# A change to a kernel

A Trainium2 kernel in Tile for eight cores. Each change is traced through the code before it is run; then its result is given, and at the end why.

## The inputs

From the reference program:

~~~python
kernel_name = 'mk_adaln_d1_jaxref_r8_b2aa2c'
~~~

The reference program's inputs, by name, type and shape, before any split over the cores:

~~~text
L0_attn_x: bfloat16 [32, 256, 128]
L0_attn_W_qkv: bfloat16 [3072, 128]
L0_attn_b_qkv: bfloat16 [3072]
L0_attn_W_o: bfloat16 [128, 1024]
L0_attn_b_o: bfloat16 [128]
L0_ffn_gate_weight: bfloat16 [32, 128]
L0_ffn_gate_bias: bfloat16 [32]
L0_ffn_w_gate: bfloat16 [32, 128, 64]
L0_ffn_w_up: bfloat16 [32, 128, 64]
L0_ffn_w_down: bfloat16 [32, 64, 128]
L0_ffn_shared_w_gate: bfloat16 [128, 64]
L0_ffn_shared_w_up: bfloat16 [128, 64]
L0_ffn_shared_w_down: bfloat16 [64, 128]
L0_ffn_anchor_w_gate: bfloat16 [16, 128, 32]
L0_ffn_anchor_w_up: bfloat16 [16, 128, 32]
L0_ffn_anchor_w_down: bfloat16 [16, 32, 128]
L0_c: bfloat16 [32, 128]
L0_wmod: bfloat16 [128, 768]
~~~

## The kernel

This version passes the check below. Parts that the changes do not touch are left out, as marked.

~~~python
from contextlib import ExitStack
from concourse import mybir
from concourse.kernels.custom_comms.mesh import tile_mesh_allgather_device
F32 = mybir.dt.float32
BF16 = mybir.dt.bfloat16
ACT = mybir.ActivationFunctionType
ALU = mybir.AluOpType
AX = mybir.AxisListType
NEG = -1.0e30
def input_shard_spec():
    ax = ("core_a", "core_b", "hbm")
    return {"L0_attn_x": (ax, None, None), "L0_c": (ax, None)}
def kernel(tc, ins, outs):
    nc = tc.nc
    x, out = ins["L0_attn_x"], outs[0]
    rg = [list(range(8))]
    V, A, G = nc.vector, nc.scalar, nc.gpsimd
    def mm(o, lhsT, rhs, start, stop):
        nc.tensor.matmul(o, lhsT=lhsT, rhs=rhs, start=start, stop=stop, skip_group_check=True)
    es = ExitStack()
    with es:
        cp = es.enter_context(tc.sbuf_pool(name="const", bufs=1))
        wk = es.enter_context(tc.sbuf_pool(name="work", bufs=2))
        pt = es.enter_context(tc.sbuf_pool(name="pt", bufs=4))
        def ct(shape, dt, name):
            return cp.tile(shape, dt, name=name)
        X = ct([128, 8, 128], BF16, "X")
        xv = x.rearrange("b (p k) d -> p b (k d)", k=2)
        Xv = X[:].rearrange("p (b k) d -> p b (k d)", k=2)
        c4 = ct([4, 128], BF16, "c4")
        nc.scalar.dma_start(out=c4[:], in_=ins["L0_c"][:, :])
        A.preload_act_table_set("natural_log_exp_and_others")
# ... lines 33 to 36 left out
        wsrc = ins["L0_attn_W_qkv"].rearrange("(j p c) D -> p j (c D)", p=128, c=3)
# ... lines 38 to 42 left out
        cwB = ct([128, 20, 1024], BF16, "cwB")
        brow = cwB[0:1, 0:3].rearrange("o a b -> o (a b)")
# ... lines 45 to 53 left out
        nc.sync.dma_start(
            out=gb16[:],
            in_=ins["L0_ffn_gate_bias"].rearrange("(o e) -> o e", o=1).to_broadcast([128, 32]),
        )
        ones = ct([128, 128], BF16, "ones")
        V.memset(ones[:], 1.0)
        ident = ct([128, 128], BF16, "ident")
        G.memset(ident[:], 1.0)
        G.affine_select(
            out=ident[:], in_=ident[:], pattern=[[1, 128]], compare_op=ALU.is_equal,
            fill=0.0, base=0, channel_multiplier=-1,
        )
        eps1 = ct([128, 1], F32, "eps1")
        V.memset(eps1[:], 1e-5)
        eps2 = ct([128, 1], F32, "eps2")
        V.memset(eps2[:], 1.1920929e-07)
        mhalf = ct([128, 4], F32, "mhalf")
        V.memset(mhalf[:], -0.5)
        one = ct([128, 1], F32, "one")
        V.memset(one[:], 1.0)
        mean = ct([128, 128], BF16, "mean")
        V.memset(mean[:], 1.0 / 128)
        maskM = ct([128, 4, 128], BF16, "maskM")
        G.memset(maskM[:], 0.0)
        G.affine_select(
            out=maskM[:], in_=maskM[:], pattern=[[0, 4], [1, 128]], compare_op=ALU.is_ge,
            fill=NEG, base=0, channel_multiplier=-1,
        )
        WqT = ct([128, 8, 128], BF16, "WqT")
        WkT = ct([128, 8, 128], BF16, "WkT")
        WvT = ct([128, 8, 128], BF16, "WvT")
        wvf = WvT[:].rearrange("p a b -> p (a b)")
        WoTb = ct([128, 4, 8, 128], BF16, "WoTb")
        bcol = ct([128, 8], BF16, "bcol")
        bv = ct([128, 1024], BF16, "bv")
        G.memset(bv[:], 0.0)
        sel = ct([128, 128], BF16, "sel")
        V.memset(sel[:], 0.0)
        V.memset(sel[0:1, :], 1.0)
        mod = ct([128, 6, 4], F32, "mod")
        gaB = ct([128, 4, 128], BF16, "gaB")
        bob = ct([1, 4, 128], BF16, "bob")
        dgb = ct([128, 4, 128], BF16, "dgb")
        gwT = ct([128, 32], BF16, "gwT")
        nT = ct([128, 1024], BF16, "nT")
        qes = ExitStack()
        qkp = qes.enter_context(tc.sbuf_pool(name="qkp", bufs=1))
        qT = qkp.tile([128, 8, 1024], BF16, name="qT")
        kT = qkp.tile([128, 8, 1024], BF16, name="kT")
        X1 = ct([128, 8, 128], F32, "X1")
        h2T = ct([128, 1024], BF16, "h2T")
        cwT = ct([48, 1024], BF16, "cwT")
        outS = ct([128, 8, 128], BF16, "outS")
        cwd = nc.dram_tensor("cwd", [48, 1024], BF16)
        wg = ct([128, 42 * 64], BF16, "wg")
        wu = ct([128, 42 * 64], BF16, "wu")
        wd = ct([128, 21, 128], BF16, "wd")
        mps = es.enter_context(tc.psum_pool(name="mps", bufs=2))
        mcur = [mps]
        es2 = ExitStack()
        vps = es2.enter_context(tc.psum_pool(name="vps", bufs=1))
        def mtile(shape, dt, name="m"):
            return mcur[0].tile(shape, dt, name=name, tag="m")
        def rsqrt_act(o, i, scale, eps):
            A.activation(o, i, ACT.Ln, bias=eps, scale=scale)
            A.activation(o, o, ACT.Exp, scale=-0.5)
        scT = ct([128, 2, 4], BF16, "scT")
        def warm(n):
            ps = vps.tile([128, 4, 128], F32, name="vp")
            for _ in range(n):
                mm(ps[:], ones[:], ones[:].unsqueeze(1).to_broadcast([128, 4, 128]), True, True)
        def mod_a():
            cps = mtile([128, 4], BF16)
            nc.tensor.transpose(cps[:], c4[:], ident[0:4, 0:4])
            sg = wk.tile([128, 4], F32, name="sg")
            A.activation(sg[:], cps[:], ACT.Exp, scale=-1.0)
            V.tensor_scalar(sg[:], sg[:], 1.0, None, ALU.add)
            V.reciprocal(sg[:], sg[:])
            scf = wk.tile([128, 4], F32, name="scf")
            V.tensor_tensor(scf[:], sg[:], cps[:], ALU.mult)
            V.tensor_copy(scT[:, 0], scf[:])
            V.tensor_tensor(scT[:, 1], scf[:], scT[:, 0], ALU.subtract)
        def mod_b():
            mp = mtile([128, 6, 4], F32)
            for j in range(6):
                for v in range(2):
                    mm(mp[:, j], wmod[:, j * 128:(j + 1) * 128], scT[:, v], j == 0 and v == 0, v == 1)
            V.tensor_copy(mod[:], mp[:])
            cv = mod[:].rearrange("p (a c) b -> p a c b", a=2)[:, :, 1]
            V.tensor_scalar(cv, cv, 1.0, None, ALU.add)
        woT = ct([128, 8, 128], BF16, "woT")
        def wo_gate(b):
            G.tensor_tensor(bob[:, b], borow[:], gaB[0:1, b], ALU.mult)
# ... lines 147 to 152 stand in the diff
            V.tensor_scalar(sgn[:], gv, 0.0, 2.0, ALU.is_ge, ALU.mult)
# ... lines 154 to 182 stand in the diff
                V.bn_stats(st[:, k], X[:, 2 * b + k])
# ... lines 184 to 218 stand in the diff
            tp = mtile([128, 4, 128], BF16)
            for j in range(4):
                nc.tensor.transpose(tp[:, j], Wn[:, 4 * g + j, c * 128:(c + 1) * 128], ident[:])
            dst = W[:, 4 * g:4 * g + 4]
            if eng is A:
                A.copy(dst, tp[:])
            else:
                eng.tensor_copy(dst, tp[:])
        def bias_prep():
            tp = mtile([128, 8], BF16)
# ... lines 229 to 279 stand in the diff
                sm = d["sm"] = pt.tile([128, 8], F32, name="sm")
                P0 = d["P0"] = pt.tile([128, 4, 256], BF16, name="P0")
                for i in range(4):
                    A.activation(P0[:, i].rearrange("p (a q) -> p a q", a=2), d["sA"][:, 0:2, i], ACT.Exp,
                                 bias=d["nA"][:, i:i + 1], accum_out=sm[:, i:i + 1])
            else:
                sm = d["sm"]
                P1 = d["P1"] = pt.tile([128, 4, 128], BF16, name="P1")
                for i in range(4):
                    A.activation(P1[:, i], d["sB"][:, i], ACT.Exp, bias=d["nB"][:, i:i + 1],
                                 accum_out=sm[:, 4 + i:5 + i])
        def values(u):
            b, g, par = units[u]
            vp = vps.tile([128, 2, 256], F32, name="vp")
            vc = (2 * g + par) * 256
            t0 = b * 256
            for _ in range(1 if u < 13 else 3):
                mm(vp[:], ones[:], ones[:].unsqueeze(1).to_broadcast([128, 4, 128]), True, True)
            mm(vp[:], sel[:], bv[:, vc:vc + 256].unsqueeze(1).to_broadcast([128, 2, 256]), True, False)
            for k in range(2):
                mm(vp[:, k], nT[:, t0 + k * 128:t0 + k * 128 + 128], wvf[:, vc:vc + 256], False, True)
            st_[u]["vp"] = vp
        def vscale(u):
            d = st_[u]
            r = pt.tile([128, 8], F32, name="r")
            V.reciprocal(r[:], d["sm"][:])
            Vs = pt.tile([128, 8, 64], BF16, name="Vs")
            V.tensor_tensor(Vs[:], d["vp"][:].rearrange("p k (i d) -> p (k i) d", d=64),
# ... lines 308 to 314 stand in the diff
            zp = mtile([128, 2, 256], F32)
            for par, uu in ((0, u - 1), (1, u)):
                P = slice(par * 64, par * 64 + 64)
                d = st_[uu]
                for j in range(2):
# ... lines 320 to 331 stand in the diff
                mm(yp[:, k], ident[:], X[:, 2 * b + k], k == 0, False)
# ... lines 333 to 341 stand in the diff
            for k in range(2):
# ... lines 343 to 379 stand in the diff
            V.tensor_tensor(scf, s[:], gb16[:].unsqueeze(1).to_broadcast([128, 4, 32]), ALU.add)
            m8 = wk.tile([128, 4, 4, 8], F32, name="m8")
            for k in range(4):
# ... lines 383 to 394 stand in the diff
            V.tensor_tensor(pen[:], gs[:, :, 0:4], gm[:, :, 1:2].to_broadcast([128, 4, 4]), ALU.is_ge)
            V.tensor_scalar(pen[:], pen[:], -1.0, 1.0e30, ALU.add, ALU.mult)
            msk = wk.tile([128, 4, 4, 8], F32, name="msk")
            mskf = msk[:].rearrange("p k a b -> p k (a b)")
# ... lines 399 to 431 stand in the diff
            for m0 in range(0, 16, 4):
# ... lines 433 to 438 stand in the diff
                                  in_=av[e].unsqueeze(0).to_broadcast([32, 4, 512]))
        def moe_weights():
            V.tensor_copy(wg[0:1, 0:1], nT[0:1, 0:1])
            V.tensor_copy(wu[0:1, 0:1], nT[0:1, 0:1])
            V.tensor_copy(wd[0:1, 0:16, 0:1], nT[0:1, 0:16].unsqueeze(2))
            for t, n in ((wg, "gate"), (wu, "up")):
                nc.sync.dma_start(out=t[:, 0:2048].rearrange("h (e i) -> h e i", i=64),
                                  in_=ins["L0_ffn_w_" + n].rearrange("e h i -> h e i"))
                nc.sync.dma_start(out=t[:, 2048:2560].rearrange("h (e i) -> h e i", i=32),
                                  in_=ins["L0_ffn_anchor_w_" + n].rearrange("e h i -> h e i"))
                nc.sync.dma_start(out=t[:, 2560:2624], in_=ins["L0_ffn_shared_w_" + n][:, :])
            nc.sync.dma_start(out=wd[:, 0:16],
                              in_=ins["L0_ffn_w_down"].rearrange("(m e) i h -> (e i) m h", e=2))
# ... lines 452 to 489 stand in the diff
            warm(3)
            qk(0, 0, 0)
            qk(0, 0, 1)
            qk(0, 1, 0)
            qk(0, 1, 1)
            mcur[0] = mps
        spA = es2.enter_context(tc.psum_pool(name="spA", bufs=2, reuse_waits="tile"))
        spB = es2.enter_context(tc.psum_pool(name="spB", bufs=1, reuse_waits="tile"))
# ... lines 498 to 555 stand in the diff
            tile_mesh_allgather_device(tc, every[c][:], mine, "R p f -> S p R f", replica_groups=rg)
            for r in range(8):
                nc.sync.dma_start(
                    out=out[4 * r + 2 * c:4 * r + 2 * c + 2].rearrange("b (p k) d -> p b (k d)", k=2),
                    in_=every[c][:, r].rearrange("p (b a) -> p b a", b=2))
        lw = es.enter_context(tc.sbuf_pool(name="lw", bufs=6, reuse_waits="tile"))
        with tc.psum_pool(name="gup", bufs=2, reuse_waits="tile") as gp, tc.psum_pool(
                name="uup", bufs=3, reuse_waits="tile") as up, tc.psum_pool(
# ... lines 564 to 623 stand in the diff
~~~

## The check

Each version is built for the chip and then run in the instruction-level simulator with its race detector on. The run must end, and the outputs must be finite and agree with the reference within bounds. A version can fail by a data race, a semaphore race, a deadlock, NaN or inf, wrong values, a read of memory that it has not written, or a refusal by the build. The simulator fills memory that was never written with NaN and refuses most reads of bytes that still belong to an earlier tile. Tile gives a tile its slot at its first write; tiles of one tag take their slots in the order in which the code first writes them, while other ready work may be reordered; a deadlock over slots is found when the kernel is built.

## Change 1, to the kernel above

~~~diff
--- before.py
+++ after.py
@@ -147,6 +147,7 @@
             V.tensor_tensor(WoTb[:, b], woT[:],
                             gaB[:, b].unsqueeze(1).to_broadcast([128, 8, 128]), ALU.mult)
         def gates():
+            yield ("V", .6, "")
             gv = mod[:].rearrange("p (a c) b -> p a c b", a=2)[:, :, 2]
             gc = ct([128, 2, 4], F32, "gc")
             sgn = ct([128, 2, 4], F32, "sgn")
@@ -154,29 +155,35 @@
             V.tensor_scalar(sgn[:], sgn[:], -1.0, None, ALU.add)
             V.tensor_tensor(gc[:], gv, sgn[:], ALU.mult)
             V.scalar_tensor_tensor(gc[:], gc[:], 0.25, sgn[:], ALU.max, ALU.mult)
+            yield ("G", 3.0, "")
             dga = ct([128, 4, 128], BF16, "dga")
             for b in range(4):
                 G.tensor_scalar(dga[:, b], ident[:], gc[:, 0, b:b + 1], 1.0, ALU.mult, ALU.mult)
-            yield
-            yield
-            yield 2
+            for b in range(4):
+                G.tensor_scalar(dgb[:, b], ident[:], gc[:, 1, b:b + 1], 1.0, ALU.mult, ALU.mult)
+            yield ("P", .27, "a")
             gp = mtile([128, 4, 128], F32)
             mm(gp[:], ones[:], dga[:], True, True)
+            yield ("A", .48, "f")
             A.copy(gaB[:], gp[:])
-            for b in range(4):
-                G.tensor_scalar(dgb[:, b], ident[:], gc[:, 1, b:b + 1], 1.0, ALU.mult, ALU.mult)
-            yield 2
+            yield ("P", .55, "a")
             tp = mtile([128, 8, 128], BF16)
             for j in range(8):
                 nc.tensor.transpose(tp[:, j], Won[:, j * 128:(j + 1) * 128], ident[:])
+            yield ("A", .9, "f")
             A.copy(woT[:], tp[:])
-            yield
-            wo_gate(0)
+            yield ("P", .05, "a")
             tp = mtile([128, 32], BF16)
             nc.tensor.transpose(tp[:], gwn[:], ident[0:32, 0:32])
+            yield ("V", .1, "f")
             V.tensor_copy(gwT[:], tp[:])
+            for b in range(4):
+                yield ("V", .62, "")
+                wo_gate(b)
         def ln1(b):
             late = b >= 2
+            E = G if late else V
+            yield ("V", .6, "")
             st = wk.tile([128, 2, 6], F32, name="st")
             mv = wk.tile([128, 2, 2], F32, name="mv")
             for k in range(2):
@@ -184,35 +191,35 @@
             for k in range(2):
                 V.bn_aggr(mv[:, k], st[:, k])
             rs = wk.tile([128, 2], F32, name="rs")
+            xh = wk.tile([128, 2, 128], BF16, name="xh")
+            yield ("G" if late else "V", 2.6 if late else 1.1, "")
             if late:
                 G.tensor_scalar(rs[:], mv[:, :, 1], 1e-5, 1.0, ALU.add, ALU.mult)
                 G.tensor_tensor(rs[:], rs[:], mhalf[:, 0:2], ALU.pow)
             else:
                 rsqrt_act(rs[:], mv[:, :, 1], 1.0, eps1[:])
-            xh = wk.tile([128, 2, 128], BF16, name="xh")
-            for k in range(2):
-                (G if late else V).tensor_scalar(xh[:, k], X[:, 2 * b + k], mv[:, k, 0:1], rs[:, k:k + 1],
-                                                 ALU.subtract, ALU.mult)
-            yield
-            if late:
-                yield
-                yield 2
+            for k in range(2):
+                E.tensor_scalar(xh[:, k], X[:, 2 * b + k], mv[:, k, 0:1], rs[:, k:k + 1],
+                                ALU.subtract, ALU.mult)
+            yield ("P", .14, "a")
             tp = mtile([128, 2, 128], BF16)
             for k in range(2):
                 nc.tensor.transpose(tp[:, k], xh[:, k], ident[:])
             hT = wk.tile([128, 256], BF16, name="hT")
             hq = wk.tile([128, 256], BF16, name="hq")
+            yield ("V", .32, "f")
             V.tensor_scalar(hT[:], tp[:].rearrange("p k t -> p (k t)"), mod[:, 1, b:b + 1], mod[:, 0, b:b + 1],
                             ALU.mult, ALU.add)
-            (G if late else V).tensor_tensor(hq[:], hT[:], hT[:], ALU.mult)
-            yield
-            if late:
-                yield 2
+            yield ("G", .65, "") if late else ("V", .2, "")
+            E.tensor_tensor(hq[:], hT[:], hT[:], ALU.mult)
+            yield ("P", .14, "a")
             sq = mtile([128, 256], F32)
             mm(sq[:], mean[:], hq[:], True, True)
             rr = wk.tile([128, 256], F32, name="rr")
+            yield ("A", .8, "f")
             rsqrt_act(rr[:], sq[:], 1.0, eps2[:])
-            (G if late else V).tensor_tensor(
+            yield ("G", .65, "") if late else ("V", .34, "")
+            E.tensor_tensor(
                 nT[:, b * 256:b * 256 + 256].rearrange("f (p k) -> f k p", k=2),
                 hT[:].rearrange("f (k p) -> f k p", k=2), rr[:].rearrange("f (k p) -> f k p", k=2), ALU.mult)
         def w_prep(c, W, g, eng):
@@ -229,51 +236,64 @@
             nc.tensor.transpose(tp[:], b8[:].rearrange("j (p c) -> j c p", c=3)[:, 1], ident[0:8, 0:8])
             V.tensor_copy(bcol[:], tp[:])
         def wv_prep(g):
+            yield ("P", .27, "a")
             tp = mtile([128, 4, 128], BF16)
             for j in range(4):
                 nc.tensor.transpose(tp[:, j], Wn[:, 4 * g + j, 256:384], ident[:])
+            yield ("V", .33, "f")
             wv = wvf.rearrange("p (g par j d) -> p g par j d", g=2, par=2, j=4)
             tv = tp[:].rearrange("p j (par d) -> p par j d", par=2)
             V.tensor_copy(wv[:, g], tv)
             bsrc = brow.rearrange("o (g j par d c) -> o g c par j d", g=2, j=4, par=2, c=3)
             bdst = bv[0:1, :].rearrange("o (g par j d) -> o g par j d", g=2, par=2, j=4)
             G.tensor_copy(bdst[:, g], bsrc[:, g, 2])
-        def qk(b, jj, c):
-            tsl = slice(b * 256, b * 256 + 256)
-            W, dst = ((WqT, qT), (WkT, kT))[c]
+        def qk_mm(b, jj, c):
+            W = (WqT, WkT)[c]
             ps = mtile([128, 2, 256], F32)
             for i in range(2):
-                mm(ps[:, i], W[:, 2 * jj + i], nT[:, tsl], True, True)
-            d = dst[:, 2 * jj:2 * jj + 2, tsl]
+                mm(ps[:, i], W[:, 2 * jj + i], nT[:, b * 256:b * 256 + 256], True, True)
+            return ps
+        def qk_ev(b, jj, c, ps):
+            d = (qT, kT)[c][:, 2 * jj:2 * jj + 2, b * 256:b * 256 + 256]
             if c == 0:
                 A.copy(d, ps[:])
             else:
                 V.tensor_tensor(d, ps[:], bcol[:, 2 * jj:2 * jj + 2].unsqueeze(2).to_broadcast([128, 2, 256]),
                                 ALU.add)
+        def qk(b, jj, c):
+            qk_ev(b, jj, c, qk_mm(b, jj, c))
         units = [(b, g, par) for b in range(4) for g in range(2) for par in range(2)]
         st_ = {}
         def scores(u, half):
+            smm(u, half)
+            smax(u, half)
+        def smax(u, half):
+            d = st_[u]
+            if half == 0:
+                V.tensor_reduce(d["nA"][:], d["sA"][:].rearrange("p a i q -> p i a q"), AX.XY, ALU.max,
+                                negate=True)
+            else:
+                V.tensor_reduce(d["nB"][:], d["sB"][:], AX.X, ALU.max, negate=True)
+        def smm(u, half):
             b, g, par = units[u]
             P = slice(par * 64, par * 64 + 64)
             t0 = b * 256
             d = st_.setdefault(u, {})
             if half == 0:
                 sp = d["sA"] = spA.tile([128, 2, 4, 128], F32, name="sA")
-                nm = d["nA"] = pt.tile([128, 4], F32, name="nA")
+                d["nA"] = pt.tile([128, 4], F32, name="nA")
                 mm(sp[:, 0], ident[:], maskM[:], True, False)
                 for i in range(4):
                     k0 = kT[P, 4 * g + i, t0:t0 + 128]
                     mm(sp[:, 0, i], k0, qT[P, 4 * g + i, t0:t0 + 128], False, True)
                     mm(sp[:, 1, i], k0, qT[P, 4 * g + i, t0 + 128:t0 + 256], i == 0, True)
-                V.tensor_reduce(nm[:], sp[:].rearrange("p a i q -> p i a q"), AX.XY, ALU.max, negate=True)
             else:
                 sp = d["sB"] = spB.tile([128, 4, 128], F32, name="sB")
-                nm = d["nB"] = pt.tile([128, 4], F32, name="nB")
+                d["nB"] = pt.tile([128, 4], F32, name="nB")
                 mm(sp[:], ident[:], maskM[:], True, False)
                 for i in range(4):
                     mm(sp[:, i], kT[P, 4 * g + i, t0 + 128:t0 + 256], qT[P, 4 * g + i, t0 + 128:t0 + 256],
                        False, True)
-                V.tensor_reduce(nm[:], sp[:], AX.X, ALU.max, negate=True)
         def exps(u, half):
             d = st_[u]
             if half == 0:
@@ -308,7 +328,7 @@
                             r[:].unsqueeze(2).to_broadcast([128, 8, 64]), ALU.mult)
             d["Vs"] = Vs
         zts = {}
-        def zstep(u, ih, eng):
+        def zmm(u, ih):
             b, g, _ = units[u]
             if b not in zts:
                 zts[b] = wk.tile([128, 8, 256], BF16, name="zT")
@@ -320,12 +340,16 @@
                     i = 2 * ih + j
                     mm(zp[P, j], d["Vs"][:, i], d["P0"][:, i], j == 0, False)
                     mm(zp[P, j, 128:256], d["Vs"][:, 4 + i], d["P1"][:, i], False, True)
+            return zp
+        def zev(u, ih, zp, eng):
+            b, g, _ = units[u]
             j0 = 4 * g + 2 * ih
             if eng is A:
                 A.copy(zts[b][:, j0:j0 + 2], zp[:])
             else:
                 V.tensor_copy(zts[b][:, j0:j0 + 2], zp[:])
         def outproj(b):
+            yield ("P", 1.75, "a")
             zT = zts[b]
             yp = mtile([128, 2, 128], F32)
             for k in range(2):
@@ -333,9 +357,9 @@
                 mm(yp[:, k], ones[0:1, :], bob[:, b], False, False)
                 for j in range(8):
                     mm(yp[:, k], zT[:, j].rearrange("f (p k) -> f k p", k=2)[:, k], WoTb[:, b, j], False, j == 7)
-            yield 3
+            yield ("A", .27, "f")
             A.copy(X1[:, 2 * b:2 * b + 2], yp[:])
-            yield 1
+            yield ("V", .65, "")
             src = X1[:, 2 * b:2 * b + 2]
             st = wk.tile([128, 2, 6], F32, name="st2")
             mv = wk.tile([128, 2, 2], F32, name="mv2")
@@ -343,37 +367,40 @@
                 V.bn_stats(st[:, k], src[:, k])
                 V.bn_aggr(mv[:, k], st[:, k])
             rs = wk.tile([128, 2], F32, name="rs2")
+            yield ("G", .9, "")
             G.tensor_scalar(rs[:], mv[:, :, 1], 1e-5, 1.0, ALU.add, ALU.mult)
             G.tensor_tensor(rs[:], rs[:], mhalf[:, 0:2], ALU.pow)
-            yield 2
+            yield ("V", .5, "")
             xh = wk.tile([128, 2, 128], BF16, name="xh2")
             for k in range(2):
                 V.tensor_scalar(xh[:, k], src[:, k], mv[:, k, 0:1], rs[:, k:k + 1],
                                 ALU.subtract, ALU.mult)
-            yield 1
+            yield ("P", .14, "a")
             tp = mtile([128, 2, 128], BF16)
             for k in range(2):
                 nc.tensor.transpose(tp[:, k], xh[:, k], ident[:])
+            yield ("V", .45, "f")
             V.tensor_scalar(h2T[:, b * 256:b * 256 + 256].rearrange("f (p k) -> f k p", k=2), tp[:],
                             mod[:, 4, b:b + 1], mod[:, 3, b:b + 1], ALU.mult, ALU.add)
             if b % 2:
-                yield 2
+                sc.at("h2T%d" % (b // 2), sc.t["V"] + .2)
                 yield from router(b // 2)
         def router(hb):
             t0 = hb * 512
+            yield ("P", .1, "a")
             lp = mtile([128, 4, 32], F32)
             for k in range(4):
                 mm(lp[:, k], h2T[:, t0 + k * 128:t0 + (k + 1) * 128], gwT[:], k == 0, True)
             s = wk.tile([128, 4, 32], F32, name="s")
-            yield 3
+            yield ("A", .55 if hb == 0 else .16, "f")
             if hb == 0:
                 A.activation(s[:], lp[:], ACT.Exp, scale=-1.0)
                 A.activation(s[:], s[:], ACT.Ln, bias=one[:])
                 A.activation(s[:], s[:], ACT.Exp, scale=-1.0)
-                yield 1
+                yield ("V", .9, "")
             else:
                 A.activation(s[:], lp[:], ACT.Tanh, scale=0.5)
-                yield
+                yield ("V", 1.0, "")
                 V.tensor_scalar(s[:], s[:], 0.5, 0.5, ALU.mult, ALU.add)
             scb = wk.tile([128, 4, 4, 8], F32, name="scb")
             scf = scb[:].rearrange("p k a b -> p k (a b)")
@@ -383,12 +410,12 @@
                 for a in range(4):
                     V.max(m8[:, k, a], scb[:, k, a])
                 if k == 1:
-                    yield 2
+                    yield ("V", .8, "")
             gs = wk.tile([128, 4, 8], F32, name="gs")
             G.memset(gs[:], NEG)
             V.tensor_tensor(gs[:, :, 0:4], m8[:, :, :, 0], m8[:, :, :, 1], ALU.add)
             gm = wk.tile([128, 4, 8], F32, name="gm")
-            yield 1
+            yield ("V", .8, "")
             for k in range(4):
                 V.max(gm[:, k], gs[:, k])
             pen = wk.tile([128, 4, 4], F32, name="pen")
@@ -399,33 +426,34 @@
             V.tensor_tensor(
                 msk[:].rearrange("p k a b -> p (k a) b"), scb[:].rearrange("p k a b -> p (k a) b"),
                 pen[:].rearrange("p k a -> p (k a)").unsqueeze(2).to_broadcast([128, 16, 8]), ALU.add)
+            yield ("V", .45, "")
             t8 = wk.tile([128, 4, 8], F32, name="t8")
             for k in range(4):
                 V.max(t8[:, k], mskf[:, k])
-            yield 2
+            yield ("V", .9, "")
             w = wk.tile([128, 4, 32], F32, name="w")
             V.tensor_tensor(w[:], mskf, t8[:, :, 5:6].to_broadcast([128, 4, 32]), ALU.is_ge)
             V.tensor_tensor(w[:], w[:], s[:], ALU.mult)
             ws = wk.tile([128, 4], F32, name="ws")
             V.tensor_reduce(ws[:], w[:], AX.X, ALU.add)
+            yield ("V", .6, "")
             V.tensor_scalar(ws[:], ws[:], 1e-20, 5.0, ALU.add, ALU.mult)
             V.reciprocal(ws[:], ws[:])
             cw = wk.tile([128, 4, 48], BF16, name="cw")
             V.tensor_tensor(cw[:, :, 0:32], w[:], ws[:].unsqueeze(2).to_broadcast([128, 4, 32]), ALU.mult)
-            yield 1
+            yield ("V", .75, "")
             oh = wk.tile([128, 4, 16, 2], F32, name="oh")
             V.tensor_tensor(oh[:].rearrange("p k a b -> p k (a b)"), mskf,
                             t8[:, :, 0:1].to_broadcast([128, 4, 32]), ALU.is_ge)
             oh2 = wk.tile([128, 4, 16], F32, name="oh2")
             V.tensor_tensor(oh2[:], oh[:, :, :, 0], oh[:, :, :, 1], ALU.max)
             V.tensor_scalar(cw[:, :, 32:48], oh2[:], 0.1, None, ALU.mult)
-            yield 2
-            if hb == 1:
-                yield
+            yield ("P", .27, "a")
             tp = mtile([48, 4, 128], BF16)
             for k in range(4):
                 nc.tensor.transpose(tp[:, k], cw[:, k], ident[:])
             hs = slice(t0, t0 + 512)
+            yield ("V", .35, "f")
             V.tensor_copy(cwT[:, hs], tp[:].rearrange("p k t -> p (k t)"))
             nc.sync.dma_start(out=cwd[:, hs], in_=cwT[:, hs])
             ev = cwd[0:32, hs].rearrange("(m e) t -> e m t", e=2)
@@ -433,6 +461,8 @@
                 for e in range(2):
                     nc.sync.dma_start(out=cwB[e * 64:(e + 1) * 64, m0:m0 + 4, hs],
                                       in_=ev[e, m0:m0 + 4].unsqueeze(0).to_broadcast([64, 4, 512]))
+            for m in range(20):
+                sc.at("cw%d_%d" % (hb, m), sc.t["V"] + 4.5 + .4 * m)
             av = cwd[32:48, hs].rearrange("(m e) t -> e m t", e=4)
             for e in range(4):
                 nc.sync.dma_start(out=cwB[e * 32:(e + 1) * 32, 16:20, hs],
@@ -452,38 +482,85 @@
             nc.sync.dma_start(out=wd[:, 16:20],
                               in_=ins["L0_ffn_anchor_w_down"].rearrange("(m e) i h -> (e i) m h", e=4))
             nc.sync.dma_start(out=wd[0:64, 20], in_=ins["L0_ffn_shared_w_down"][:, :])
-        class Fill:
+        class Sched:
             def __init__(self):
-                self.chains = []
-            def add(self, g, slot=None):
-                self.chains.append([g, slot])
-            def step(self, slot=None):
-                for c in list(self.chains):
-                    if slot and c[1] and c[1] != slot:
-                        continue
-                    try:
-                        c[1] = next(c[0])
-                    except StopIteration:
-                        self.chains.remove(c)
-            def flush(self):
-                while self.chains:
-                    self.step()
-        fill = Fill()
+                self.t = {"P": 0.0, "A": 0.0, "V": 0.0, "G": 0.0}
+                self.ev = {}
+                self.ops = []
+                self.rel = []
+            def at(self, name, t):
+                self.ev[name] = t
+            def op(self, name, opts, deps=(), bias=0.0, m=""):
+                self.ops.append([name, opts, list(deps), bias, m, None])
+            def chain(self, name, gen, deps=(), bias=0.4):
+                self.step(name, gen, deps, bias, "")
+            def step(self, name, gen, deps, bias, hold, last=0.0):
+                try:
+                    eng, us, m = next(gen)[:3]
+                except StopIteration:
+                    self.ev[name] = last
+                    return
+                self.ops.append([name, [(eng, us, None)], list(deps), bias, m, (gen, hold)])
+            def run(self, until=None):
+                while self.ops and not (until and all(u in self.ev for u in until)):
+                    best = None
+                    for o in self.ops:
+                        name, opts, deps, bias, m, ch = o
+                        if any(d not in self.ev for d in deps):
+                            continue
+                        r = max([self.ev[d] for d in deps], default=0.0)
+                        if "a" in m:
+                            if len(self.rel) >= 2:
+                                if self.rel[-2] is None:
+                                    continue
+                                r = max(r, self.rel[-2])
+                        for k, (eng, us, fn) in enumerate(opts):
+                            st = max(self.t[eng], r)
+                            key = st + (bias if "f" not in m else -0.4)
+                            if best is None or key < best[0]:
+                                best = (key, st, o, k)
+                    assert best is not None, [o[0] for o in self.ops]
+                    _, st, o, k = best
+                    name, opts, deps, bias, m, ch = o
+                    eng, us, fn = opts[k]
+                    self.ops.remove(o)
+                    fin = st + us
+                    self.t[eng] = fin
+                    done = fin + 0.2
+                    hold = None
+                    if "a" in m:
+                        self.rel.append(None)
+                        hold = len(self.rel) - 1
+                        self.held[name] = hold
+                    if "f" in m:
+                        key = name if name in self.held else name + ("mm",)
+                        self.rel[self.held.pop(key)] = done
+                    if ch:
+                        self.ev[(name, "seg")] = done
+                        self.step(name, ch[0], [(name, "seg")], bias, hold, done)
+                    else:
+                        fn()
+                        self.ev[name] = done
+            held = {}
+        sc = Sched()
         ET = mybir.EngineType
         man = es.enter_context(tc.manual_schedule(engines={ET.PE, ET.Activation, ET.DVE}))
         with tc.psum_pool(name="pro", bufs=5) as pro:
             mcur[0] = pro
+            def go(gen, n):
+                for _ in range(n):
+                    next(gen, None)
             l0, l1 = ln1(0), ln1(1)
             warm(5)
-            next(l0)
+            go(l0, 3)
             mod_a()
             warm(3)
-            next(l1)
+            go(l1, 3)
             mod_b()
             warm(1)
-            next(l0)
+            go(l0, 3)
             w_prep(0, WqT, 0, A)
-            next(l0, None)
+            go(l0, 3)
             w_prep(1, WkT, 0, A)
             bias_prep()
             w_prep(0, WqT, 1, A)
@@ -498,58 +575,78 @@
         scores(0, 0)
         scores(0, 1)
         w_prep(1, WkT, 1, V)
-        scores(1, 0)
         moe_weights()
-        qkw = [(b, 2 * g + i, c) for b in range(4) for g in range(2) for i in range(2) for c in range(2)][4:]
-        def nqk(n):
-            for _ in range(n):
-                if qkw:
-                    qk(*qkw.pop(0))
-        exps(0, 0)
-        nqk(2)
-        next(l1)
-        exps(0, 1)
-        nqk(2)
-        scores(1, 1)
-        wv_prep(0)
-        next(l1, None)
-        scores(2, 0)
-        values(0)
-        wv_prep(1)
-        starts = {1: lambda: ln1(2), 2: gates, 5: lambda: ln1(3)}
-        for u in range(1, 16):
-            if u > 1:
-                scores(u, 1)
-            fill.step(1)
-            exps(u, 0)
-            nqk(2)
-            vscale(u - 1)
-            if u in (7, 10, 12):
-                wo_gate({7: 1, 10: 2, 12: 3}[u])
-            if u in starts:
-                fill.add(starts[u]())
-            fill.step(2)
-            if u + 2 < 16:
-                scores(u + 2, 0)
-            exps(u, 1)
-            if u >= 2:
-                zstep(u - 1 - u % 2, u % 2, (A, V)[u % 2])
-            values(u)
-            fill.step(3)
-            if u in (5, 9, 13):
-                fill.add(outproj((u - 5) // 4), 2)
-        vscale(15)
+        def l1rest():
+            yield ("P", .14, "a")
+            next(l1)
+            yield ("V", .32, "f")
+            next(l1)
+            yield ("V", .2, "")
+            next(l1)
+            yield ("P", .14, "a")
+            next(l1)
+            yield ("A", .8, "f")
+            next(l1)
+            yield ("V", .34, "")
+            next(l1, None)
+        sc.t.update({"P": 0.0, "A": 0.9, "V": 1.2, "G": 0.0})
+        for h in "AB":
+            sc.at(("M" + h, 0), 0.9)
+        for k in range(2):
+            sc.at(("Q", 0, k, 0), 0.0)
+            sc.at(("Q", 0, k, 1), 0.0)
+        sc.at("ln0", 0.0)
+        sc.chain("ln1", l1rest(), bias=.1)
+        for g in range(2):
+            sc.chain("wv%d" % g, wv_prep(g), deps=[("EA", g)] if g else [], bias=.1)
+        sc.chain("ln2", ln1(2), deps=[("EB", 1)])
+        sc.chain("gates", gates(), deps=[("EA", 2)])
+        sc.chain("ln3", ln1(3), deps=[("EA", 5)])
+        def unit(u):
+            b, g, par = units[u]
+            n = u // 2
+            box = {}
+            if par == 0 and n > 0:
+                for i in range(2):
+                    for c in range(2):
+                        def f(i=i, c=c):
+                            box[i, c] = qk_mm(b, 2 * g + i, c)
+                        def e(i=i, c=c):
+                            qk_ev(b, 2 * g + i, c, box[i, c])
+                        sc.op(("Q", n, i, c, "mm"), [("P", .27, f)],
+                              ["ln%d" % b] + ([("EA", 2 * n - 5 + i)] if 2 * n - 5 + i >= 0 else []),
+                              bias=.1, m="a")
+                        sc.op(("Q", n, i, c), [(("A", .48, e) if c == 0 else ("V", .6, e))],
+                              [("Q", n, i, c, "mm")], m="f")
+            qd = [("Q", n, i, c) for i in range(2) for c in range(2)]
+            if u > 0:
+                sc.op(("SA", u), [("P", .9, lambda: smm(u, 0))], qd + ([("EA", u - 2)] if u > 1 else []))
+                sc.op(("MA", u), [("V", 1.13, lambda: smax(u, 0))], [("SA", u)])
+                sc.op(("SB", u), [("P", .63, lambda: smm(u, 1))], qd + [("EB", u - 1)])
+                sc.op(("MB", u), [("V", .6, lambda: smax(u, 1))], [("SB", u)], bias=-.3)
+            z4 = [("Z", n - 2, ih, "mm") for ih in range(2)] if u >= 4 else []
+            sc.op(("EA", u), [("A", 1.8, lambda: exps(u, 0))], [("MA", u)] + z4)
+            sc.op(("EB", u), [("A", 1.38, lambda: exps(u, 1))], [("MB", u), ("EA", u)])
+            sc.op(("VP", u), [("P", .8, lambda: values(u))],
+                  ["ln%d" % b, "wv%d" % g] + ([("VS", u - 1)] if u else []), bias=.2)
+            sc.op(("VS", u), [("V", .85, lambda: vscale(u))], [("EB", u), ("VP", u)], bias=-.1)
+            if par == 1:
+                for ih in range(2):
+                    def zf(ih=ih):
+                        box["z", ih] = zmm(u, ih)
+                    def ze(eng, ih=ih):
+                        return lambda: zev(u, ih, box["z", ih], eng)
+                    sc.op(("Z", n, ih, "mm"), [("P", .5, zf)], [("VS", u), ("VS", u - 1)], bias=.1, m="a")
+                    sc.op(("Z", n, ih), [("A", .48, ze(A)), ("V", .6, ze(V))], [("Z", n, ih, "mm")], m="f")
+        for u in range(16):
+            unit(u)
+        for b in range(4):
+            sc.chain("op%d" % b, outproj(b), bias=.1 if b % 2 else .3,
+                     deps=["gates"] + [("Z", 2 * b + g, ih) for g in range(2) for ih in range(2)])
+        sc.run(until=[("VS", 15)])
         qes.close()
         es2.close()
         lp = es.enter_context(tc.sbuf_pool(name="late", bufs=1, reuse_waits="tile"))
-        def fin():
-            zstep(15, 0, A)
-            zstep(15, 1, V)
-            yield
-            yield
-            yield
-            yield from outproj(3)
-        fill.add(fin())
         every = [lp.tile([128, 8, 512], BF16, name=f"every{c}") for c in range(2)]
         def send(c):
             mine = outS[:, 4 * c:4 * c + 4].rearrange("p a b -> p (a b)")
@@ -564,60 +661,76 @@
                 name="oup", bufs=1, reuse_waits="tile") as op_:
             items = [(c, m) for c in range(2) for m in [20] + list(range(20))]
             acc = {}
-            def front(i):
+            def item(i):
                 c, m = items[i]
                 hs = slice(c * 512, c * 512 + 512)
                 n = 64 if m == 20 else 128
-                g_ = gp.tile([128, 512], F32, name="g_")
-                u_ = up.tile([128, 512], F32, name="u_")
-                mm(g_[0:n], wg[:, m * 128:m * 128 + n], h2T[:, hs], True, True)
-                if i < 3:
-                    mm(u_[:], ones[:], ones[:].unsqueeze(1).to_broadcast([128, 4, 128]), True, True)
-                mm(u_[0:n], wu[:, m * 128:m * 128 + n], h2T[:, hs], True, True)
-                s_ = lw.tile([128, 512], BF16, name="s_")
-                A.activation(s_[0:n], g_[0:n], ACT.Silu)
-                return g_, u_, s_, n
-            def mid(i, fr):
-                c, m = items[i]
-                hs = slice(c * 512, c * 512 + 512)
-                g_, u_, s_, n = fr
-                a_ = lw.tile([128, 512], BF16, name="a_")
-                if c == 0 and m < 20:
-                    us = lw.tile([128, 512], BF16, name="us")
-                    A.copy(us[0:n], u_[0:n])
-                    V.tensor_tensor(a_[0:n], us[0:n], s_[0:n], ALU.mult)
-                else:
-                    V.tensor_tensor(a_[0:n], u_[0:n], s_[0:n], ALU.mult)
+                d = {}
+                def f_g():
+                    d["g"] = gp.tile([128, 512], F32, name="g_")
+                    if i < 4:
+                        mm(d["g"][:], ones[:], ones[:].unsqueeze(1).to_broadcast([128, 4, 128]), True, True)
+                    mm(d["g"][0:n], wg[:, m * 128:m * 128 + n], h2T[:, hs], True, True)
+                def f_u():
+                    d["u"] = up.tile([128, 512], F32, name="u_")
+                    mm(d["u"][0:n], wu[:, m * 128:m * 128 + n], h2T[:, hs], True, True)
+                def f_s():
+                    d["s"] = lw.tile([128, 512], BF16, name="s_")
+                    A.activation(d["s"][0:n], d["g"][0:n], ACT.Silu)
+                def f_c():
+                    d["us"] = lw.tile([128, 512], BF16, name="us")
+                    A.copy(d["us"][0:n], d["u"][0:n])
+                    sc.op(("M", i), [("V", .36, lambda: f_m("us"))], [("C", i), ("S", i)])
+                def f_cv():
+                    f_m("u")
+                    sc.at(("M", i), sc.t["V"] + .1)
+                def f_m(k):
+                    d["a"] = lw.tile([128, 512], BF16, name="a_")
+                    V.tensor_tensor(d["a"][0:n], d[k][0:n], d["s"][0:n], ALU.mult)
+                def f_w(eng):
+                    def f():
+                        d["a2"] = lw.tile([128, 512], BF16, name="a2")
+                        eng.tensor_tensor(d["a2"][:], d["a"][:], cwB[:, m, hs], ALU.mult)
+                    return f
+                def f_d():
+                    if m == 20:
+                        acc[c] = op_.tile([128, 512], F32, name="op")
+                    mm(acc[c][:], wd[0:n, m], d["a" if m == 20 else "a2"][0:n], m == 20, m == 19)
+                def dep(k, x):
+                    return [(k, x)] if x >= 0 else []
+                h2 = ["op%d" % (2 * c), "h2T%d" % c]
+                sc.op(("G", i), [("P", .27, f_g)], h2 + dep("G", i - 1) + dep("S", i - 2))
+                sc.op(("U", i), [("P", .27, f_u)], h2 + dep("U", i - 1) + dep("C", i - 3))
+                sc.op(("S", i), [("A", .5, f_s)], [("G", i)] + dep("D", i - 6) + dep("S", i - 1))
+                sc.op(("C", i), [("A", .48, f_c), ("V", .62, f_cv)], [("U", i), ("S", i)] + dep("C", i - 1),
+                      bias=-.05)
                 if m < 20:
-                    a2 = lw.tile([128, 512], BF16, name="a2")
-                    eng = G if (m % 4 != 3 if c == 0 else m % 5 in (0, 2, 4)) else V
-                    eng.tensor_tensor(a2[:], a_[:], cwB[:, m, hs], ALU.mult)
-                    a_ = a2
-                return a_, n
-            def back(i, am):
-                c, m = items[i]
-                a_, n = am
-                if m == 20:
-                    acc[c] = op_.tile([128, 512], F32, name="op")
-                mm(acc[c][:], wd[0:n, m], a_[0:n], m == 20, m == 19)
-                if m == 19:
-                    fo = wk.tile([128, 512], BF16, name="fo")
-                    A.copy(fo[:], acc[c][:])
-                    fp = mtile([128, 4, 128], F32)
+                    sc.op(("W", i), [("V", .38, f_w(V)), ("G", 1.12, f_w(G))],
+                          [("M", i), "cw%d_%d" % (c, m)])
+                sc.op(("D", i), [("P", .27, f_d)], [("W", i) if m < 20 else ("M", i)] + dep("D", i - 1)
+                      + (["FO0"] if c else []), bias=-.2)
+            def fo_(c):
+                def f():
+                    box["fo", c] = wk.tile([128, 512], BF16, name="fo")
+                    A.copy(box["fo", c][:], acc[c][:])
+                return f
+            def fp_(c):
+                def f():
+                    fp = box["fp", c] = mtile([128, 4, 128], F32)
                     for t in range(4):
-                        fv = fo[:, t // 2 * 256:t // 2 * 256 + 256].rearrange("f (p k) -> f k p", k=2)
+                        fv = box["fo", c][:, t // 2 * 256:t // 2 * 256 + 256].rearrange("f (p k) -> f k p", k=2)
                         mm(fp[:, t], fv[:, t % 2], dgb[:, 2 * c + t // 2], t == 0, True)
-                    V.tensor_tensor(outS[:, 4 * c:4 * c + 4], fp[:], X1[:, 4 * c:4 * c + 4], ALU.add)
+                return f
+            def os_(c):
+                def f():
+                    V.tensor_tensor(outS[:, 4 * c:4 * c + 4], box["fp", c][:], X1[:, 4 * c:4 * c + 4], ALU.add)
                     send(c)
-            fr, am = {}, {}
-            N = len(items)
-            for i in range(N + 5):
-                if i == 21:
-                    fill.flush()
-                if i < N:
-                    fr[i] = front(i)
-                if 0 <= i - 1 < N:
-                    am[i - 1] = mid(i - 1, fr.pop(i - 1))
-                fill.step()
-                if 0 <= i - 5 < N:
-                    back(i - 5, am.pop(i - 5))
+                return f
+            box = {}
+            for i in range(len(items)):
+                item(i)
+            for c in range(2):
+                sc.op("FO%d" % c, [("A", .48, fo_(c))], [("D", 21 * c + 20)], bias=-.2)
+                sc.op(("FP", c, "mm"), [("P", .3, fp_(c))], ["FO%d" % c], m="a")
+                sc.op(("FP", c), [("V", .6, os_(c))], [("FP", c, "mm")], m="f")
+            sc.run()
~~~

### Trace

**Step 1. Hunks in diff order.**
- `gates()`: yields become `(engine, us, mark)`. All four `dgb` products join `dga`, and `wo_gate(0..3)` moves in. It touches `gc`, `dga`, `dgb`, `gaB`, `woT`, `gwT` and tag "m".
- `ln1`: more yields, with `E = G if late else V`.
- `wv_prep` becomes a generator. `qk` splits into `qk_mm`/`qk_ev`, and `scores` into `smm`/`smax`.
- `zstep` splits into `zmm`/`zev`. `outproj` and `router` get tuple yields and `sc.at` marks.
- `Fill` becomes `Sched`, a list scheduler running while the kernel is traced.
- Prologue: `go(l0, 3)`, `go(l1, 3)`; `scores(1, 0)` leaves.
- The unit loop becomes ops SA, MA, SB, MB, EA, EB, VP, VS, Q, Z. `fin()` goes.
- The expert loop becomes ops G, U, S, C, M, W, D, FO, FP over pools of 2, 3 and 1 banks and `lw` with 6 slots.

**Step 2. Do the `next` counts match the generators?** `ln1` yields eight times: V, V (or G), P a, V f, V (or G), P a, A f, V (or G). `go(l0, 3)` runs stats and `xh` and stops before the transposes. The second three run transposes, `hT` and `hq`; the last three run `sq`, `rr` and the `nT` write, ending it. `l1` gets three, and `l1rest` makes six: transposes, `hT`, `hq`, `sq`, `rr`, `nT`. Its marks a, f, "", a, f, "" fit what each `next` emits. `nT` is complete for b=0 before `qk(0, 0, 0)`, and for b=1 when "ln1" enters `ev`.

**Step 3. Can `Sched` drop or stall an op?** `chain` runs a generator to its first yield. Each pick runs one segment, and `StopIteration` records `ev[name]`. An "a" segment appends None to `rel`, and "f" pops `held`. Chain names match directly; `("Z", n, ih)` is found as `name + ("mm",)`, likewise Q and FP. Every "f" waits only for its own "a", so the `rel[-2] is None` skip always clears. `("MA",0)`, `("MB",0)`, `("Q",0,..)` and "ln0" come from `sc.at`. The assertion has no path to fire from these names.

**Step 4. Tag "m", two slots in `mps`.** Can a third tile be emitted while two await evacuation? The third needs `rel[-2]` set, so the tile two back has its reader already emitted. `outproj`: `yp` a, `A.copy` f; `xh2` transpose a, V f. `router`: `lp` a, A f, then `tp` a, V f. `gates` has three such pairs, each with the reader in the very next segment. The prologue's last `mps` tile, in `w_prep(1, WkT, 1, V)`, is read before the scheduler starts. No hold-and-wait arises here.

**Step 5. Score banks.** `sA` is 4096 bytes, two banks, twice; `sB` one; `vp` one; `mps` two: eight. SA(1) reuses nothing; SA(2) has dep EA(0); SA(15) has EA(13). SB(u) has EB(u-1), VP(u) has VS(u-1). Each reader is therefore emitted before the next writer of its slot, which manual order on PE, Activation and DVE needs.

**Step 6. `pt`, four slots.** `P0` at u=4 takes unit 0's slot. EA(4) depends on both `("Z", 0, ih, "mm")`, which read units 0 and 1. At u=5 n-2=0 again, covering unit 1. At u=15 n-2=5, covering units 10 and 11, and 11 is u-4. `P1` comes after EA(u); `Vs` and `r` come after EB(u); `sm`'s reader VS(u-4) precedes that Z. `nA` and `nB` are covered by EA(u-2) and EB(u-1).

**Step 7. `wk`, two slots.** Do three `ln1` chains overlap? ln3 waits for EA(5); EA(5) needs SA(5), then Q with n=2, then "ln1". So at most ln2 and ln3 are live. For `zT`, b=2 is first written by Z(4), after VS(9), and its slot's last reader is op0's matmul. No dep forces op0 first: if it came later, Activation could wait on a PE instruction behind score work that itself needs Activation. By the durations, op0 is ready after "gates" and Z(1), around units 4 to 6. Per unit, Activation carries about 3.9 us against PE's 3.4 and DVE's 3.2, so those two keep gaps. The key `st + bias` with bias .3 or .4 lets a chain into a gap. Around four units separate op0 from Z(4), and op1, with bias .1, has the same distance to Z(6). This order rests on the model's numbers, not on a dep, and the margin is wide.

**Step 8. Stop at VS(15).** `run(until=...)` leaves Z(7) and parts of the op chains. `qes.close()` ends `qT`/`kT`: all SA/SB were emitted, because VS(15) needs EB(15) and VP(15). `es2.close()` ends `spA`, `spB` and `vps`, whose last readers are EA, EB and VS of 15. Remaining Z ops use `Vs`, `P0`, `P1`, `mps` and `wk`, all open.

**Step 9. Expert pools.** 2+3+1 banks plus two of `mps` is eight. G(i) needs S(i-2), the reader of `g_`. U(i) needs C(i-3); C on V includes the product, so `u_` is fully read. `op` for c=1 is allocated in D(21), which depends on "FO0". FO0 needs D(20), item m=19; FO1 needs D(41).

**Step 10. `lw`, six slots.** S(i) needs D(i-6), hence W and M of i-6. M and W of i follow S(i), so live `s_`, `a_` and `a2` fall within six indices. `us` is read at M, covered likewise. M order may swap, since `bias=-.05` lets C(i+1) on V beat M(i); the live count stays at six at most. Whether a swapped release can delay one slot is not decided by the printed lines; D's bias of -.2 emits releases early.

**Step 11. Is data produced before it is read?** G(i) needs "op0" and "h2T0"; `sc.at` follows the odd `h2T` write, and op0's end follows the even one. "cw0_m" is marked before the anchor DMAs are traced, yet the same segment traces them before any W can be picked. `brow` shares `cwB`, but both `wv_prep` reads precede the router. `outproj` depends on the whole of "gates", so `bob` and `WoTb` exist for each b, and `dgb` and `gwT` too. The item with m=20 uses 64 rows throughout.

**Step 12. Operand legality.** `f_m("u")` has one PSUM input, `u_`, with `s_` in SBUF; the Trainium skill's PSUM page allows VectorE one PSUM tensor input. `f_w(G)` touches SBUF only, and late `hq` on G reads `hT` and writes `hq`, both SBUF. The warm matmul in `f_g` is followed by a start=True matmul over the rows read, so its values never reach Silu.

**Step 13. Weighing.** No fault is established. The riskiest spot is `zT` reuse at Z(4) against op0, kept by early readiness after Z(1); next is the six-slot `a2` rotation, closed by `dep("D", i - 6)`. Should either margin fail, a deadlock at build would come first. The forecast is a pass.

Verdict before the run: it passes the check (chance of passing: 79 in 100).

### Result

The version deadlocked.

~~~text
concourse.bass_interp.DeadlockException: Deadlock detected!
Tile zT_1075 (needed by I-1096, InstTensorCopy from kernel.py::350) is waiting for a slot of tag 'zT' (without tag= or offset=, a tile's tag is its name) of pool 'work' (bufs=2); all of that tag's slots are held by zT_560, zT_809.
Tile m_1113 (needed by I-1114, InstMatmult from kernel.py::19) is waiting for a slot of tag 'm' (without tag= or offset=, a tile's tag is its name) of pool 'mps' (bufs=2); all of that tag's slots are held by m_1076, m_1086.
If the tiles on a line above must be live at the same time, raise bufs= for their tag or give some of them another tag.
Core 0, ins I-1109, InstActivation from kernel.py::309 deadlocked waiting for instruction I-1095, InstTensorCopy from kernel.py::348 to start in instruction I-1109
Core 0, ins I-1110, InstActivation from kernel.py::309 deadlocked waiting for instruction I-1109, InstActivation from kernel.py::309 to start in instruction I-1110
Core 0, ins I-1111, InstActivation from kernel.py::309 deadlocked waiting for instruction I-1109, InstActivation from kernel.py::309 to start in instruction I-1111
Core 0, ins I-1115, InstMatmult from kernel.py::19 deadlocked waiting for instruction I-1114, InstMatmult from kernel.py::19 to start in instruction I-1115
Core 0, ins I-1116, InstTensorTensor from kernel.py::261 deadlocked waiting for instruction I-1115, InstMatmult from kernel.py::19 to complete in instruction I-1116
Core 0, ins I-1116, InstTensorTensor from kernel.py::261 deadlocked waiting for i
~~~

## Trying a fix

Step 7 describes this fault but trusts its margin. zT_1075, needed by I-1096, finds both slots held by zT_560 and zT_809, while m_1113 finds tag 'm' full. The repair needs a dependency from `outproj(b - 2)`'s matmuls to Z; tags such as mv2 need one between op chains.

~~~diff
--- before.py
+++ after.py
@@ -358,4 +358,5 @@
                 for j in range(8):
                     mm(yp[:, k], zT[:, j].rearrange("f (p k) -> f k p", k=2)[:, k], WoTb[:, b, j], False, j == 7)
+            sc.at("yp%d" % b, sc.t["P"] + .2)
             yield ("A", .27, "f")
             A.copy(X1[:, 2 * b:2 * b + 2], yp[:])
@@ -637,5 +638,6 @@
                     def ze(eng, ih=ih):
                         return lambda: zev(u, ih, box["z", ih], eng)
-                    sc.op(("Z", n, ih, "mm"), [("P", .5, zf)], [("VS", u), ("VS", u - 1)], bias=.1, m="a")
+                    sc.op(("Z", n, ih, "mm"), [("P", .5, zf)],
+                          [("VS", u), ("VS", u - 1)] + (["yp%d" % (b - 2)] if b > 1 else []), bias=.1, m="a")
                     sc.op(("Z", n, ih), [("A", .48, ze(A)), ("V", .6, ze(V))], [("Z", n, ih, "mm")], m="f")
         for u in range(16):
@@ -643,5 +645,6 @@
         for b in range(4):
             sc.chain("op%d" % b, outproj(b), bias=.1 if b % 2 else .3,
-                     deps=["gates"] + [("Z", 2 * b + g, ih) for g in range(2) for ih in range(2)])
+                     deps=["gates"] + [("Z", 2 * b + g, ih) for g in range(2) for ih in range(2)]
+                     + (["op%d" % (b - 2)] if b > 1 else []))
         sc.run(until=[("VS", 15)])
         qes.close()
~~~

Every Z matmul of b=2 or 3 now follows all reads of the zT two batches back, whichever of its two pairs comes first. Chains two apart no longer overlap, so tags like mv2 and the router's tiles stay within two. No cycle arises: op0 needs only gates and Z of pairs 0 and 1. No memory is added. The remaining risk is a second fault hidden in the expert stage or in left-out lines. Chance of passing: 80 in 100.

The patched version passed the check.

The run confirms that the build now ends and the check passes; the patched version was not run on a chip. By the code, the `yp%d` edge alone removes the reported fault. The `op%d` edge gives up overlap, since op3 waits for all of op1, `router(0)` included. Another place stays open: `router(0)` in op1 reads the b=0 half of `h2T`, and no dependency puts op0's write first; op3 and op2 are alike.

## Why change 1 failed

A slot of `wk.tile([128, 8, 256], BF16, name="zT")` frees only after its tile's last reader, and `manual_schedule` fixes the order on PE, Activation and DVE, so that reader must be placed before whatever on its own engine waits for the slot, directly or through other work. Here the picks put the Z copies of b=2 (lines 348 and 350) and a later `qk_mm` ahead of `outproj(0)`'s matmuls. The copies wait for the slot of zT_560, which those matmuls still have to read, and PE stops before them at I-1114, whose `m` tile waits for the two tiles that the copies evacuate. Before the change the loop position did this: `outproj(0)` was added at u=5 and stepped at u=6, before `zstep(9, 0)` at u=10.

On a chip. The build stops while the instructions are being ordered, so no program exists and nothing reaches a chip.

The trace in hindsight. Step 7 reached the place and named the risk, then closed it with "This order rests on the model's numbers, not on a dep, and the margin is wide." The margin was never computed. `deps=["gates"]` makes op0 wait for the whole chain, ending in four `("V", .62, "")` segments at the default bias 0.4 on a busy DVE. op0 itself then asks PE for 1.75 at bias .3 against Z at .1. The load figures disagree too: 3.9 for Activation implies one Z copy per pair of units there, and then DVE carries 2.58 + .6 + .3 = 3.48, not 3.2. Running the picks, or treating the missing edge as open, would have shown it.

Step 4's "No hold-and-wait arises here" is false: `rel` shows only that an evacuation was traced, and that evacuation can itself wait for a zT slot. Step 11 missed an order of the same kind: `router(0)`, run inside op1, reads the b=0 half of `h2T`, and no dep puts op0's write of it first. The patched version does not add one, so there the order still rests on the picks. Step 13 guessed the right failure type but forecast a pass.

To carry over. When a greedy tracing-time scheduler replaces fixed placement under manual engine order, require for every pool tag an order that the code guarantees, by a path of dependencies or a fixed place, from the old tile's last reader to the new tile's first writer; estimated durations do not supply one. Check too whether an evacuation that frees one tag needs a slot of another.
